# A change to a kernel

A Trainium2 kernel in raw Bass. Each change is traced through the code before it is run; then its result is given, and at the end why.

## The inputs

From the reference program:

~~~python
kernel_name = 'mk_cond_seq_d2_seqx_r4_d7d582'
~~~

The reference program's inputs, by name, type and shape:

~~~text
x: float32 [2, 1024, 256]
cond_1024: float32 [2, 256]
L0_cond_W_mod: float32 [256, 1536]
L0_cond_b_mod: float32 [1536]
L0_cond_W_qkv: float32 [256, 3072]
L0_cond_W_out: float32 [1024, 256]
L0_cond_b_out: float32 [256]
L0_cond_W1: float32 [256, 1024]
L0_cond_b1: float32 [1024]
L0_cond_W2: float32 [1024, 256]
L0_cond_b2: float32 [256]
L1_cond_norm_g: float32 [256]
L1_cond_norm_b: float32 [256]
L1_cond_Wq: float32 [256, 256]
L1_cond_bq: float32 [256]
L1_cond_Wk: float32 [256, 256]
L1_cond_bk: float32 [256]
L1_cond_Wv: float32 [256, 256]
L1_cond_bv: float32 [256]
L1_cond_emb_W: float32 [256, 512]
L1_cond_emb_b: float32 [512]
L1_cond_sn_g: float32 [256]
L1_cond_sn_b: float32 [256]
L1_cond_out_W: float32 [256, 256]
L1_cond_out_b: float32 [256]
~~~

## The kernel

This version passes the check below. Parts that the changes do not touch are left out, as marked.

~~~python
from contextlib import ExitStack
import concourse.bass as bass
from concourse import mybir
F32 = mybir.dt.float32
F32R = mybir.dt.float32r
ACT = mybir.ActivationFunctionType
ALU = mybir.AluOpType
AX = mybir.AxisListType
P = 128
B, T, D = 2, 1024, 256
KD = D // P
TT = T // P
CH = 512
NC = T // CH
TPC = CH // P
HEADS, DH = 16, 64
PAIRS = HEADS // 2
MLP = 1024
MB = MLP // P
H1, DH1 = 16, 16
EPS = 1e-5
MOD_OPS = B * 8
STEPS = NC * TT
ST_CREDIT = STEPS + 1
EXP_CREDIT = 2
PV_CREDIT = STEPS + 4
PRESUM_CREDIT = TT - 1
SUM_CREDIT = 2
DMA_CREDIT = 16
RING_PRO = 6 + 2 + 16
RING_IT = 16 + RING_PRO
RING_B = RING_PRO + (PAIRS - 1) * RING_IT + 16
SMALL_B = 4 * PAIRS
OT_SPLIT = {0: 0, 1: 1, 2: 2, 3: 3, 4: 4, 5: 5, 10: 6}
WO_SPLIT = 6
LAST_SPLIT = 12
VECTOR_ADDS = 13
NORM_STEPS = {9: 0, 11: 1}
LN1_AFTER = 3
SIDE = {
    0: [("max", 1, 0)],
    1: [("max", 1, 1), ("max", 1, 2)],
    2: [("max", 1, 3), ("proj", 0)],
    3: [("max", 1, 4), ("proj", 1)],
    4: [("max", 1, 5), ("max", 1, 6)],
    5: [("max", 1, 7), ("proj", 2)],
    6: [("m", 1), ("proj", 3)],
    7: [("sum", 1), ("proj", 4)],
    8: [("proj", 5)],
    9: [("max", 0, 0), ("max", 0, 1)],
    10: [("max", 0, 2), ("max", 0, 3)],
    11: [("max", 0, 4), ("max", 0, 5)],
    12: [("max", 0, 6), ("max", 0, 7)],
    13: [("m", 0)],
    14: [("vt", 0), ("sum", 0)],
    15: [("vt", 1)],
}
BESIDE_W2 = [("proj", k) for k in (0, 1, 4, 2, 3, 5)] + [("vt", 0), ("vt", 1)]
PROLOGUE = BESIDE_W2 + [("max", 0, u) for u in range(8)] + [("m", 0)]
def small_use(p, item):
    if isinstance(p, int) and (p, item) == (0, ("m", 1)):
        return 1
    if isinstance(p, int) and (p, item) == (PAIRS - 1, ("sum", 0)):
        return p * 4 + 2
    return p * 4 + {("m", 1): 0, ("sum", 1): 1, ("m", 0): 2, ("sum", 0): 3}[item]
LAST_SUM = 9
def side_items(p, s):
    out = []
    for item in SIDE[s]:
        of_next = item[0] in ("proj", "vt") or item[0] in ("max", "m") and item[1] == 0
        if of_next and isinstance(p, int) and p == PAIRS - 1:
            continue
        if item == ("sum", 1) and isinstance(p, int) and p == 0:
            continue
        if item == ("sum", 0) and isinstance(p, int) and p == PAIRS - 1:
            continue
        out.append((of_next,) + item)
    if s == LAST_SUM and isinstance(p, int) and p == PAIRS - 1:
        out.append((False, "sum", 0))
    return out
def wait_alone(eng, sem, value, tick):
    eng.wait_ge(sem, value)
    eng.sem_inc(tick, 1)
def ln_seq(b, k):
    if k == 0:
        return (b - 1) * 4 + 1 if b else 0
    return b * 4 + k + (1 if b < B - 1 else 0)
class Ring:
    def __init__(self, base):
        self.base, self.k = base, 0
    def take(self):
        bank, before = self.k % 2, self.base + self.k // 2
        self.k += 1
        return bank, before
def for_pairs(eng, emit):
    emit(0, 0)
    with eng.Fori(0, (PAIRS - 2) // 2) as two:
        emit(two * 2 + 1, 1)
        emit(two * 2 + 2, 0)
    emit(PAIRS - 1, 1)
def dit_kernel(nc, x, cond, W_mod, b_mod, W_qkv, W_out, b_out, W1, b1, W2, b2,
               norm_g, norm_b, Wq, bq, Wk, bk, Wv, bv, emb_W, emb_b, sn_g, sn_b, out_W, out_b, out):
    with ExitStack() as ctx:
        place = [(nc.sbuf_base + 31) // 32 * 32]
        def at(name, shape, dt, offset):
            return nc.alloc_sbuf_tensor_at(name, shape, dt, offset=offset)
        def sb(name, shape, dt=F32):
            n = 4
            for s in shape[1:]:
                n *= s
            t = at(name, shape, dt, place[0])
            place[0] += (n + 31) // 32 * 32
            return t
        def sem(name):
            return ctx.enter_context(nc.semaphore(name))
# ... lines 116 to 131 left out
        xs = sb("xs", [P, TT, D])
        x_next = at("x_next", [P, TT, D], F32, place[0])
        xnh = sb("xnh", [P, KD, T], F32R)
        xn = at("xn", [P, KD, T], F32, place[0])
        xnl = sb("xnl", [P, KD, T], F32R)
        OT0 = place[0]
        OT = sb("OT", [P, PAIRS, T])
        OTl = at("OTl", [P, PAIRS, T], F32R, OT0)
        KE = at("KE", [P, KD, T], F32, OT0)
        KN = at("KN", [P, TT, D], F32, OT0 + 8192)
        QV = at("QV", [P, TT, 2 * D], F32, OT0 + 16384)
# ... lines 143 to 190 left out
        QT = at("QT", [P, KD, T], F32, k1 + 16384)
        xTh = at("xTh", [P, KD, T], F32R, k1 + 24576)
        Y = at("Y", [P, TT, D], F32, k1 + 24576)
        def qv_of(w):
            return w[:, 0:KD * 2 * D].rearrange("p (k n) -> p k n", k=KD)
        def k_of(w):
            return w[:, KD * 2 * D:KD * 3 * D].rearrange("p (k n) -> p k n", k=KD)
# ... lines 198 to 206 left out
        ps = ctx.enter_context(nc.psum_tensor("ps", [P, 8, 512], F32))
# ... lines 208 to 219 left out
        modps, mod_done, mod_step = sem("modps"), sem("mod_done"), sem("mod_step")
        x_ld, xn_ld = [sem("x_ld0"), sem("x_ld1")], [sem("xn_ld0"), sem("xn_ld1")]
        x_st = sem("x_st")
        stat_done, mv_done, veps_done, rstd_done, xhat_done = (
            sem("stat_done"), sem("mv_done"), sem("veps_done"), sem("rstd_done"), sem("xhat_done"))
        lnT_full, lnT_done, xnh_done, xnl_done = sem("lnT_full"), sem("lnT_done"), sem("xnh_done"), sem("xnl_done")
        w_ld, wh_done, w_done, neg_done = sem("w_ld"), sem("wh_done"), sem("w_done"), sem("neg_done")
# ... lines 227 to 252 left out
        def _(sp):
# ... lines 254 to 260 left out
            def load_w(b, p):
                g = b * PAIRS + p
                sp.wait_ge(w_done, g + 1)
                for k in range(KD):
                    sp.dma_start(wraw[:, k, :, :], wqkv_v[k, :, :, bass.ds(p * P, P)]).then_inc(w_ld, 16)
# ... lines 266 to 278 left out
            def max_rows(b, p, par, c, used):
                sp.wait_ge(small_free, b * SMALL_B + used + 2)
                for h in range(2):
                    sp.dma_start(qm[par][h][DH:DH + 2, c * CH:(c + 1) * CH].bitcast(F32),
                                 mrow[2 * h:2 * h + 2, :].bitcast(F32)).then_inc(m_ld, 16)
# ... lines 284 to 305 left out
            for b in range(B):
                def pair(p, par):
                    last = isinstance(p, int) and p == PAIRS - 1
                    if not last:
                        if not (isinstance(p, int) and p == 0):
                            load_w(b, p + 1)
                        assemble(b, p + 1, 1 - par, 0)
                    elif b < B - 1:
                        load_w(b + 1, 0)
                        sp.wait_ge(vT_done, 2 * (b + 1) * PAIRS + 1)
                        for h in range(2):
                            sp.dma_start(x_next[:, h * 4:h * 4 + 4, :], x_v[b + 1, :, h * 4:h * 4 + 4, :]).then_inc(xn_ld[h], 16)
                    max_rows(b, p, par, 1, small_use(p, ("m", 1)))
                    if not last:
                        assemble(b, p + 1, 1 - par, 1)
                        max_rows(b, p + 1, 1 - par, 0, small_use(p, ("m", 0)))
# ... lines 322 to 347 left out
        def _(pool):
            g_ = nc.gpsimd
            g_.memset(ident[:, :], 0.0).then_inc(mask_a, 1)
            g_.memset(blockdiag[:, :], 1.0).then_inc(mask_a, 1)
            g_.memset(ones[:, :], 1.0).then_inc(mask_a, 1)
            g_.memset(nhalf[:, :], -0.5).then_inc(mask_a, 1)
            pool.wait_ge(mask_a, 4)
            g_.affine_select(out=ident[:, :], in_=ident[:, :], compare_op=ALU.not_equal, fill=1.0, base=0,
                             pattern=[[-1, P]], channel_multiplier=1).then_inc(mask_b, 1)
            bd = blockdiag[:, :].rearrange("p (c l) -> p c l", l=DH1)
            g_.affine_select(out=bd, in_=bd, compare_op=ALU.is_ge, fill=0.0, base=0,
                             pattern=[[-DH1, P // DH1], [0, DH1]], channel_multiplier=1).then_inc(mask_b, 1)
            pool.wait_ge(mask_b, 2)
            g_.affine_select(out=bd, in_=bd, compare_op=ALU.is_ge, fill=0.0, base=DH1 - 1,
                             pattern=[[DH1, P // DH1], [0, DH1]], channel_multiplier=-1).then_inc(consts, 1)
            def minus_ones(par, before):
                for h in range(2):
                    g_.memset(km[par][h][DH:DH + 2, :].bitcast(F32), -1.0).then_inc(neg_done, 1)
                    pool.wait_ge(neg_done, before + h + 1)
            def layer_norm(b, k, halves=(0, 1)):
                for h in halves:
                    n = ln_seq(b, k) * 2 + h
                    hs = slice(h * 4, h * 4 + 4)
                    pool.wait_ge(mv_done, n + 1)
                    g_.tensor_scalar(veps[:, hs], mv[:, hs, 1], EPS, 1.0, ALU.add, ALU.mult).then_inc(veps_done, 1)
                    pool.wait_ge(veps_done, n + 1)
                    g_.tensor_tensor(rstd[:, hs], veps[:, hs], nhalf[:, :], ALU.pow).then_inc(rstd_done, 1)
            def split_w(b, p):
                g = b * PAIRS + p
                pool.wait_ge(w_ld, 32 * (g + 1))
                wait_alone(pool, vT_done, 2 * g + 1, tick)
                g_.tensor_copy(wh[:, :, :, :], wraw[:, :, :, :]).then_inc(wh_done, 1)
                pool.wait_ge(wh_done, g + 1)
                g_.tensor_tensor(wl[:, :, :, :], wraw[:, :, :, :], wh[:, :, :, :].bitcast(F32),
                                 ALU.subtract).then_inc(w_done, 1)
            pool.wait_ge(consts, 1)
            minus_ones(0, 0)
            layer_norm(0, 0)
            split_w(0, 0)
            split_w(0, 1)
            for b in range(B):
                def pair(p, par):
                    if not (isinstance(p, int) and p in (0, PAIRS - 1)):
                        split_w(b, p + 1)
                    elif p == PAIRS - 1 and b < B - 1:
                        split_w(b + 1, 0)
                    g = b * PAIRS + p
                    for s in range(STEPS):
                        c, t = divmod(s, TT)
                        last = isinstance(p, int) and p == PAIRS - 1
                        if last and b < B - 1 and s in NORM_STEPS:
                            pool.wait_ge(presum_done, (g * 2 + 1) * (TT - 1) + min(s, VECTOR_ADDS) - 1 - TT + PRESUM_CREDIT)
                            layer_norm(b + 1, 0, [NORM_STEPS[s]])
                        if last and s >= VECTOR_ADDS:
                            continue
                        if t == 0:
                            pool.wait_ge(sum_full, g * 2 + c - 1 + SUM_CREDIT)
                            continue
                        n = (g * 2 + c) * (TT - 1) + t
                        pool.wait_ge(exp_done, g * STEPS + s + 1 + EXP_CREDIT)
                        if isinstance(p, int) and p == 0 and s == 1:
                            pool.wait_ge(w_done, g + 1 + 1 + 1)
                            minus_ones(1, 2 + 4 * b)
                        if t > 1:
                            pool.wait_ge(presum_done, n - 1 + PRESUM_CREDIT)
                        other = pb[:, (s - 1) % 4, :, :] if t == 1 else acc[:, c, :, :]
                        g_.tensor_tensor(acc[:, c, :, :], other, pb[:, s % 4, :, :],
                                         ALU.add).then_inc(presum_done, 1)
                for_pairs(pool, pair)
                first = b < B - 1
                pool.wait_ge(w1h_done, b + 1)
                g_.tensor_tensor(W1l[:, :, :], W1s[:, :, :], W1h[:, :, :].bitcast(F32), ALU.subtract).then_inc(w1l_done, 1)
                pool.wait_ge(w1l_done, b + 1)
                layer_norm(b, 1, [0])
                pool.wait_ge(w2h_done, b + 1)
                g_.tensor_tensor(W2l[:, :, :], W2s[:, :, :], W2h[:, :, :].bitcast(F32), ALU.subtract).then_inc(w2l_done, 1)
                pool.wait_ge(w2l_done, b + 1)
                layer_norm(b, 1, [1])
                pool.wait_ge(l1h_done, b + 1)
                g_.tensor_tensor(Wqvkl[:, :], Wqvk[:, :], Wqvkh[:, :].bitcast(F32), ALU.subtract).then_inc(l1l_done, 1)
                pool.wait_ge(l1l_done, b + 1)
                layer_norm(b, 2)
                if first:
                    pool.wait_ge(y_full, b * 24 + 16)
                    pool.wait_ge(rstd_done, (ln_seq(b, 2) + 1) * 2)
                    minus_ones(0, 4 + 4 * b)
                    split_w(b + 1, 1)
                layer_norm(b, 3)
        @block.vector
        def _(dve):
            v = nc.vector
            for s, n in ((exp_done, EXP_CREDIT), (pv_done, PV_CREDIT), (st_full, ST_CREDIT),
                         (presum_done, PRESUM_CREDIT), (sum_full, SUM_CREDIT), (asm_ld[0], DMA_CREDIT), (asm_ld[1], DMA_CREDIT),
                         (m_ld, DMA_CREDIT), (ring_free[0], 1), (ring_free[1], 1),
                         (small_free, 1), (mT_full, 1), (o_free, 1), (norm_done, 1), (y_free, 4),
                         (w_done, 1), (vT_done, 1), (qv_done, 4), (ya_done, 2)):
                dve.sem_inc(s, n)
            def first_modulation():
                dve.wait_ge(msa_ps, 1)
                for b in range(B):
                    v.tensor_tensor(mc[:, 0:4, b], ps[:, 0, 0:8].rearrange("p (j b) -> p j b", b=B)[:, :, b],
                                    cols[:, 0:4], ALU.add).then_inc(msa_step, 1)
                dve.wait_ge(msa_step, 2)
                for b in range(B):
                    v.tensor_scalar(affs[:, b, 0, 0, :], mc[:, 2:4, b], 1.0, None, ALU.add).then_inc(msa_done, 1)
                    v.tensor_copy(affs[:, b, 1, 0, :], mc[:, 0:2, b]).then_inc(msa_done, 1)
            def modulation():
                dve.wait_ge(modps, 1)
                for b in range(B):
                    v.tensor_tensor(mc[:, 6:10, b], ps[:, 4, 0:8].rearrange("p (j b) -> p j b", b=B)[:, :, b],
                                    cols[:, 6:10], ALU.add).then_inc(mod_step, 1)
                    v.tensor_tensor(mc[:, 12:16, b], ps[:, 4, 8:16].rearrange("p (j b) -> p j b", b=B)[:, :, b],
                                    cols[:, 12:16], ALU.add).then_inc(mod_step, 1)
                dve.wait_ge(modps, 3)
                for b in range(B):
                    v.tensor_tensor(gates[:, b, 0:2, :], ps[:, 2 + b, :].rearrange("p (g d) -> p g d", g=2),
                                    gb[:, :, :], ALU.add).then_inc(mod_step, 1)
                dve.wait_ge(mod_step, 6)
                for b in range(B):
                    v.tensor_scalar(affs[:, b, 0, 1, :], mc[:, 8:10, b], 1.0, None, ALU.add).then_inc(mod_done, 1)
                    v.tensor_copy(affs[:, b, 1, 1, :], mc[:, 6:8, b]).then_inc(mod_done, 1)
# ... lines 469 to 479 left out
            def tile_statistics(src, t):
                i = v.bn_stats(stat[:, t, :], src[:, t, :])
                if t % 4 == 3:
                    i.then_inc(stat_done, 1)
            def statistics(b, k, h, src=None):
                n = ln_seq(b, k) * 2 + h
                if src is not None:
                    for t in range(h * 4, h * 4 + 4):
                        tile_statistics(src, t)
                dve.wait_ge(stat_done, n + 1)
                for t in range(h * 4, h * 4 + 4):
                    i = v.bn_aggr(mv[:, t, :], stat[:, t, :])
                i.then_inc(mv_done, 1)
            def scale_rows(b, k, h, src):
                n = ln_seq(b, k) * 2 + h
                to = xh_next if k == 0 else xh
                dve.wait_ge(mv_done, n + 1)
                dve.wait_ge(rstd_done, n + 1)
                for t in range(h * 4, h * 4 + 4):
                    i = v.tensor_scalar(to[:, t, :], src[:, t, :], mv[:, t, 0:1], rstd[:, t:t + 1],
                                        ALU.subtract, ALU.mult)
                i.then_inc(xhat_done, 1)
            def residual(b, j0, gate, t):
                j = b * 24 + j0 + t
# ... lines 504 to 512 left out
            def normalise(b, p, c, used):
                g2 = (b * PAIRS + p) * 2 + c
                dve.wait_ge(sum_full, g2 + 1 + SUM_CREDIT)
                dve.wait_ge(norm_done, g2 + 1)
                v.reciprocal(rec[:, :], small_ps).then_inc(small_free, 1)
                dve.wait_ge(small_free, b * SMALL_B + used + 2)
                dve.wait_ge(o_free, g2 + 1 + 1)
                v.tensor_tensor(OT[:, bass.ds(p, 1), c * CH:(c + 1) * CH].rearrange("p o n -> p (o n)"), o_raw[:, :], rec[:, :],
                                ALU.mult).then_inc(norm_done, 1)
            def side(b, p, item, r):
                if item[0] == "proj":
                    k = item[1]
                    bank, before = r.take()
                    if k < 4:
                        dst, lead = (ql, qh) if k % 2 == 0 else (kl, kh)
                        cs = slice((k // 2) * CH, (k // 2 + 1) * CH)
                        dve.wait_ge(lead_done, (b * PAIRS + p) * 4 + k + 1)
                        v.tensor_tensor(dst[:, cs], ring[bank], lead[:, cs].bitcast(F32),
                                        ALU.subtract).then_inc(ring_free[bank], 1)
                        dve.wait_ge(ring_free[bank], before + 2)
                        dve.sem_inc(rest_done, 1)
                elif item[0] == "vt":
                    r.take()
                elif item[0] == "max":
                    taken = []
                    for kc in range(2):
                        bank, before = r.take()
                        taken.append((bank, before))
                        dve.wait_ge(ring_full[bank], before + 1)
                        v.tensor_reduce(mpart[:, item[2], kc:kc + 1], ring[bank], AX.X,
                                        ALU.max).then_inc(ring_free[bank], 1)
                    if item[2] == 7:
                        n = (b * PAIRS + p) * 2 + item[1]
                        for bank, before in taken:
                            dve.wait_ge(ring_free[bank], before + 2)
                        v.tensor_reduce(mx[:, :], mpart[:, :, :], AX.X, ALU.max).then_inc(mx_step, 1)
                        dve.wait_ge(mx_step, 3 * n + 1)
                        dve.wait_ge(mT_full, n + 1)
                        mx_v = mx[:, :].rearrange("p (h t) -> p t h", h=2)
                        v.tensor_copy(ml[:, :, :, 0], mx_v).then_inc(mx_step, 1)
                        dve.wait_ge(mx_step, 3 * n + 2)
                        v.tensor_tensor(ml[:, :, :, 1], mx_v, ml[:, :, :, 0].bitcast(F32),
                                        ALU.subtract).then_inc(mx_step, 1)
            def norm_rest(b, h):
                for k in range(KD):
                    dve.wait_ge(lnT_done, (ln_seq(b, 0) * 2 + h) * 2 + k + 1)
                    cs = slice(h * CH, (h + 1) * CH)
                    v.tensor_tensor(xnl[:, k, cs], xn[:, k, cs], xnh[:, k, cs].bitcast(F32),
                                    ALU.subtract).then_inc(xnl_done, 1)
            def attention_rest(b, p, cs):
                dve.wait_ge(oh_done, b * (PAIRS + 1) + p + (2 if p == PAIRS - 1 and cs.start else 1))
                v.tensor_tensor(OTl[:, p, cs], OT[:, p, cs], OTh[:, p, cs].bitcast(F32), ALU.subtract).then_inc(ol_done, 1)
            def gelu_rest(b, n):
                c, m = divmod(n, MB)
                cs = slice(c * CH, (c + 1) * CH)
                dve.wait_ge(gelu_done, b * 16 + n + 1)
                v.tensor_tensor(OTl[:, m, cs], OT[:, m, cs], OTh[:, m, cs].bitcast(F32), ALU.subtract).then_inc(gl_done, 1)
            def rows_rest(b, k, h):
                for j in range(KD):
                    dve.wait_ge(lnT_done, (ln_seq(b, k) * 2 + h) * 2 + j + 1)
                    cs = slice(h * CH, (h + 1) * CH)
                    v.tensor_tensor(xTl[:, j, cs], xT[:, j, cs], xTh[:, j, cs].bitcast(F32), ALU.subtract).then_inc(xl_done, 1)
            for h in range(2):
                dve.wait_ge(x_ld[h], 16)
                statistics(0, 0, h, xs)
            for h in range(2):
                scale_rows(0, 0, h, xs)
            first_modulation()
            for h in range(2):
                norm_rest(0, h)
            dve.wait_ge(silu_done, 1)
            for b in range(B):
                for k in range(KD):
                    v.tensor_copy(scb[:, b, k, :], sc[:, b, k:k + 1].to_broadcast([P, P])).then_inc(scb_done, 1)
            r = Ring(0)
            for item in PROLOGUE:
                side(0, 0, item, r)
            modulation()
            for b in range(B):
                next_ring = Ring((b + 1) * (RING_B // 2))
                def beside(*wanted):
                    for item in wanted:
                        if b < B - 1:
                            side(b + 1, 0, item, next_ring)
                def pair(p, par):
                    r = Ring(b * (RING_B // 2) + RING_PRO // 2 + p * (RING_IT // 2))
                    for s in range(STEPS):
                        if s >= VECTOR_ADDS and isinstance(p, int) and p == PAIRS - 1:
                            g = b * PAIRS + p
                            n = (g * 2 + 1) * (TT - 1) + s - TT
                            dve.wait_ge(exp_done, g * STEPS + s + 1 + EXP_CREDIT)
                            dve.wait_ge(presum_done, n - 1 + PRESUM_CREDIT)
                            v.tensor_tensor(acc[:, 1, :, :], acc[:, 1, :, :], pb[:, s % 4, :, :], ALU.add).then_inc(presum_done, 1)
                        for of_next, *item in side_items(p, s):
                            if item[0] == "sum":
                                if item[1] == 1:
                                    normalise(b, p - 1, 1, small_use(p, ("sum", 1)))
                                else:
                                    normalise(b, p, 0, small_use(p, ("sum", 0)))
                            else:
                                side(b, p + 1 if of_next else p, item, r)
                        if isinstance(p, int) and p == PAIRS - 1:
                            if b < B - 1 and s in NORM_STEPS:
                                h = NORM_STEPS[s]
                                dve.wait_ge(xn_ld[h], (b + 1) * 16)
                                statistics(b + 1, 0, h, x_next)
                                scale_rows(b + 1, 0, h, x_next)
                            if s == LAST_SPLIT:
                                attention_rest(b, PAIRS - 1, slice(0, CH))
                            if s in OT_SPLIT:
                                attention_rest(b, OT_SPLIT[s], slice(0, T))
                            if s == WO_SPLIT:
                                dve.wait_ge(woh_done, b + 1)
                                v.tensor_tensor(Wol[:, :, :], Wo[:, :, :], Woh[:, :, :].bitcast(F32),
                                                ALU.subtract).then_inc(wol_done, 1)
                for_pairs(dve, pair)
                normalise(b, PAIRS - 1, 1, SMALL_B - 1)
                attention_rest(b, PAIRS - 1, slice(CH, T))
                dve.wait_ge(norm_done, (b + 1) * PAIRS * 2 + 1)
                for h in range(2):
                    dve.wait_ge(x_ld[h], (b + 1) * 16)
                    for t in range(h * 4, h * 4 + 4):
                        if t == 6:
                            rows_rest(b, 1, 0)
                        residual(b, 0, 0, t)
                        dve.wait_ge(resid_done, b * 24 + t + 1)
                        tile_statistics(xs, t)
                    statistics(b, 1, h)
                    scale_rows(b, 1, h, xs)
                if b < B - 1:
                    for h in range(2):
                        norm_rest(b + 1, h)
                for n in range(NC * MB):
                    gelu_rest(b, n)
                    if n == LN1_AFTER:
                        rows_rest(b, 1, 1)
                dve.wait_ge(l1_ld, 96 * b + 96)
                for h in range(2):
                    for t in range(h * 4, h * 4 + 4):
                        if t == 7:
                            rows_rest(b, 2, 0)
                        residual(b, 8, 1, t)
                        dve.wait_ge(resid_done, b * 24 + 8 + t + 1)
                        tile_statistics(xs, t)
                        beside(BESIDE_W2[t])
                    statistics(b, 2, h)
                    scale_rows(b, 2, h, xs)
                def add_bias(t):
                    dve.wait_ge(qv_full, b * 8 + t + 1)
                    v.tensor_tensor(QV[:, t, :], qv_ps[t], qvbias[:, :], ALU.add).then_inc(qv_done, 1)
                def heads_of(h):
                    return QV[:, h * 4:h * 4 + 4, 0:D].rearrange("p t (h d) -> p t h d", d=DH1)
                def of_head(x, h):
                    return x[:, h * 4:h * 4 + 4, :].unsqueeze(3).to_broadcast([P, 4, H1, DH1])
                def less_max(h):
                    q = heads_of(h)
                    dve.wait_ge(qv_done, b * 8 + 4 * h + 4 + 4)
                    v.tensor_reduce(qmx[:, h * 4:h * 4 + 4, :], q, AX.X, ALU.max).then_inc(q_step, 1)
                    dve.wait_ge(q_step, b * 6 + 3 * h + 1)
                    v.tensor_tensor(q, q, of_head(qmx, h), ALU.subtract).then_inc(qsub_done, 1)
                def over_sum(h, before):
                    q = heads_of(h)
                    dve.wait_ge(qexp_done, b * 2 + h + 1)
                    v.tensor_reduce(qsum[:, h * 4:h * 4 + 4, :], q, AX.X, ALU.add).then_inc(q_step, 1)
                    dve.wait_ge(q_step, b * 6 + before + 1)
                    v.reciprocal(qrs[:, h * 4:h * 4 + 4, :], qsum[:, h * 4:h * 4 + 4, :]).then_inc(q_step, 1)
                    dve.wait_ge(q_step, b * 6 + before + 2)
                    v.tensor_tensor(q, q, of_head(qrs, h), ALU.mult).then_inc(q_done, 1)
                add_bias(0)
# ... lines 682 to 708 left out
                for h in range(2):
                    for t in range(4 * h, 4 * h + 4):
                        dve.wait_ge(ya_done, b * 8 + t + 1 + 2)
                        tile_statistics(Y, t)
                    statistics(b, 3, h)
                    scale_rows(b, 3, h, Y)
                    if h == 0:
                        beside(("max", 0, 6), ("max", 0, 7))
# ... lines 717 to 719 left out
        def _(act):
            a = nc.scalar
            act.wait_ge(early_ld, 48)
            a.activation(sc[:, :, :], cT[:, :, :], ACT.Silu).then_inc(silu_done, 1)
            def layer_norm(b, k, func, halves=(0, 1)):
                for h in halves:
                    for j in range(KD):
                        n = (ln_seq(b, k) * 2 + h) * 2 + j
                        cs = slice(h * CH, (h + 1) * CH)
                        act.wait_ge(lnT_full, n + 1)
                        if k == 0:
                            lead = xnh
                        elif k < 3:
                            lead = xTh
                        if k < 3:
                            a.activation(lead[:, j, cs], ps[:, 4 + j, :], func,
                                         bias=affs[:, b, 1, k, j:j + 1], scale=affs[:, b, 0, k, j:j + 1])
                        to = xn[:, j, cs] if k == 0 else xT[:, j, cs]
                        a.activation(to, ps[:, 4 + j, :], func,
                                     bias=affs[:, b, 1, k, j:j + 1], scale=affs[:, b, 0, k, j:j + 1]).then_inc(lnT_done, 1)
            def side(b, p, par, item, r, used):
                g = b * PAIRS + p
                if item[0] == "proj":
                    k = item[1]
                    bank, before = r.take()
                    act.wait_ge(ring_full[bank], before + 1)
                    cs = slice((k // 2) * CH, (k // 2 + 1) * CH)
                    if k == 0:
                        for h in range(2):
                            act.wait_ge(asm_ld[h], g * 96 + DMA_CREDIT)
                    if k < 4:
                        lead = qh if k % 2 == 0 else kh
                        a.copy(lead[:, cs], ring[bank]).then_inc(lead_done, 1)
                    else:
                        c = k - 4
                        a.copy(vT[:, c * CH:(c + 1) * CH], ring[bank]).then_inc(vT_done, 1)
                        act.wait_ge(vT_done, 2 * g + c + 1 + 1)
                        act.sem_inc(ring_free[bank], 1)
                elif item[0] == "vt":
                    c = item[1]
                    bank, before = r.take()
                    act.wait_ge(ring_full[bank], before + 1)
                    if c == 0:
                        act.wait_ge(pv_done, g * STEPS + PV_CREDIT - STEPS)
                    a.copy(vn[par][:, c * 4:c * 4 + 4, :],
                           ring[bank].rearrange("p (t n) -> p t n", n=P)).then_inc(ring_free[bank], 1)
                elif item[0] == "max":
                    r.take()
                    r.take()
                elif item[0] == "m":
                    n = g * 2 + item[1]
                    act.wait_ge(mT_full, n + 1 + 1)
                    act.wait_ge(m_ld, 32 * n + DMA_CREDIT)
                    a.copy(mrow[:, :], small_ps[0:4, :]).then_inc(small_free, 1)
            def attention_lead(b, p, cs):
                last_half = p == PAIRS - 1 and cs.stop == CH
                act.wait_ge(norm_done, (b * PAIRS + p) * 2 + (1 if last_half else 2) + 1)
                a.copy(OTh[:, p, cs], OT[:, p, cs]).then_inc(oh_done, 1)
            def take_output(b, p, c):
                g = b * PAIRS + p
                act.wait_ge(pv_done, g * STEPS + (c + 1) * TT + PV_CREDIT)
                act.wait_ge(norm_done, g * 2 + c + 1)
                a.copy(o_raw[:, :], o_ps).then_inc(o_free, 1)
            act.wait_ge(msa_done, 4)
            layer_norm(0, 0, ACT.Identity)
            r = Ring(0)
            for item in PROLOGUE:
                side(0, 0, 0, item, r, 0)
            act.wait_ge(mod_done, MOD_OPS)
            for b in range(B):
                next_ring = Ring((b + 1) * (RING_B // 2))
                def beside(*wanted):
                    for item in wanted:
                        if b < B - 1:
                            side(b + 1, 0, 0, item, next_ring, 0)
                def pair(p, par):
                    r = Ring(b * (RING_B // 2) + RING_PRO // 2 + p * (RING_IT // 2))
                    g = b * PAIRS + p
                    for s in range(STEPS):
                        S = g * STEPS + s
                        act.wait_ge(st_full, S + 1 + ST_CREDIT)
                        act.wait_ge(pv_done, S - 3 + PV_CREDIT)
                        c, t = divmod(s, TT)
                        done = (g * 2 + c) * (TT - 1) + t - 4 if t > 4 else \
                            (g * 2 + c) * (TT - 1) + 1 if t == 4 else (g * 2 + c - 1) * (TT - 1) + t + 4
                        act.wait_ge(presum_done, done + PRESUM_CREDIT)
                        a.activation(pb[:, s % 4, :, :], st[s % 2], ACT.Exp, scale=DH ** -0.5).then_inc(exp_done, 1)
                        if s == 0 and not (isinstance(p, int) and p == 0):
                            take_output(b, p - 1, 1)
                        if s == TT:
                            take_output(b, p, 0)
                        for of_next, *item in side_items(p, s):
                            if item[0] != "sum":
                                side(b, p + 1 if of_next else p, 1 - par if of_next else par, item, r, 0)
                        if isinstance(p, int) and p == PAIRS - 1:
                            if s == LAST_SPLIT:
                                attention_lead(b, PAIRS - 1, slice(0, CH))
                            if s in OT_SPLIT:
                                attention_lead(b, OT_SPLIT[s], slice(0, T))
                            if s == WO_SPLIT:
                                for h in range(2):
                                    act.wait_ge(asm_ld[h], (b + 1) * PAIRS * 96 + DMA_CREDIT)
                                act.wait_ge(wo_ld, 16)
                                a.copy(Woh[:, :, :], Wo[:, :, :]).then_inc(woh_done, 1)
                for_pairs(act, pair)
                take_output(b, PAIRS - 1, 1)
                attention_lead(b, PAIRS - 1, slice(CH, T))
                act.wait_ge(w1_ld, 16 * (b + 1))
                a.copy(W1h[:, :, :], W1s[:, :, :]).then_inc(w1h_done, 1)
                if b < B - 1:
                    layer_norm(b + 1, 0, ACT.Identity)
                act.wait_ge(w2_ld, 16 * (b + 1))
                a.copy(W2h[:, :, :], W2s[:, :, :]).then_inc(w2h_done, 1)
                layer_norm(b, 1, ACT.Identity, [0])
                for n in range(NC * MB):
                    c, m = divmod(n, MB)
                    act.wait_ge(h_full, b * 16 + n + 1)
                    cs = slice(c * CH, (c + 1) * CH)
                    a.activation(OTh[:, m, cs], ps[:, m % 4, :], ACT.Gelu, bias=b1c[:, m:m + 1])
                    a.activation(OT[:, m, cs], ps[:, m % 4, :], ACT.Gelu,
                                 bias=b1c[:, m:m + 1]).then_inc(gelu_done, 1)
                    if n == LN1_AFTER:
                        layer_norm(b, 1, ACT.Identity, [1])
                act.wait_ge(l1_ld, 96 * (b + 1))
                a.copy(Wqvkh[:, :], Wqvk[:, :]).then_inc(l1h_done, 1)
                beside(*BESIDE_W2[:7])
                layer_norm(b, 2, ACT.Identity, [0])
                beside(BESIDE_W2[7])
                layer_norm(b, 2, ACT.Identity, [1])
                def query_exp(h):
                    act.wait_ge(qsub_done, b * 2 + h + 1)
                    a.activation(QV[:, h * 4:h * 4 + 4, 0:D], QV[:, h * 4:h * 4 + 4, 0:D], ACT.Exp).then_inc(qexp_done, 1)
                query_exp(0)
                for h in range(KD):
                    act.wait_ge(kb_step, b * 6 + h * 3 + 3)
                    a.activation(KE[:, h, :], ps[:, 2 * h:2 * h + 2, :].rearrange("p c n -> p (c n)"), ACT.Exp,
                                 bias=knb[:, h:h + 1], accum_out=ksum[:, h:h + 1]).then_inc(ke_done, 1)
                query_exp(1)
                for h in range(KD):
                    for c in range(2):
                        act.wait_ge(kn_full, b * 4 + h * 2 + c + 1)
                        a.copy(KN[:, c * 4:c * 4 + 4, h * P:(h + 1) * P],
                               ps[:, 2 * h + c, :].rearrange("p (t n) -> p t n", n=P)).then_inc(kn_done, 1)
                for c in range(2):
                    for h in range(KD):
                        act.wait_ge(qt_full, b * 4 + c * 2 + h + 1)
                        a.copy(QT[:, h, c * CH:(c + 1) * CH], ps[:, 4 + h, :]).then_inc(qt_done, 1)
                for t in range(TT):
                    act.wait_ge(ya_full, b * 8 + t + 1)
                    a.copy(Y[:, t, :], ps[:, 2 + t % 2, 0:D]).then_inc(ya_done, 1)
                layer_norm(b, 3, ACT.Silu)
                beside(*[("max", 0, u) for u in range(8)], ("m", 0))
        @block.tensor
        def _(pe):
            mm = nc.tensor.matmul
            def modulation_columns(bank, columns):
                for n, j in enumerate(columns):
                    w = Wm if j < 12 else We
                    col = (j if j < 12 else j - 12) * P
                    at_col = 2 * n
                    for k in range(KD):
                        i = mm(ps[:, bank, at_col:at_col + 2], w[:, k, col:col + P], sc[:, :, k], start=(k == 0), stop=(k == KD - 1))
                return i
            def gates_of(b):
                for n, first in ((0, 2 * D), (1, 5 * D)):
                    for k in range(KD):
                        i = mm(ps[:, 2 + b, n * D:(n + 1) * D], scb[:, b, k, :], Wm[:, k, first:first + D],
                               start=(k == 0), stop=(k == KD - 1))
                i.then_inc(modps, 1)
            def layer_norm(b, k, h):
                n = ln_seq(b, k) * 2 + h
                pe.wait_ge(xhat_done, n + 1)
                if n:
                    pe.wait_ge(lnT_done, 2 * n)
                rows_of = xh_next if k == 0 else xh
                for j in range(KD):
                    for t in range(4):
                        i = nc.tensor.transpose(ps[:, 4 + j, t * P:(t + 1) * P],
                                                rows_of[:, h * 4 + t, j * P:(j + 1) * P], ident[:, :])
                    i.then_inc(lnT_full, 1)
            def side(b, p, par, item, r):
                g = b * PAIRS + p
                if item[0] == "proj":
                    k = item[1]
                    s = k % 2 if k < 4 else 2
                    c = k // 2 if k < 4 else k - 4
                    if k == 0:
                        pe.wait_ge(w_done, g + 1 + 1)
                    bank, before = r.take()
                    pe.wait_ge(ring_free[bank], before + 1)
                    cs = slice(c * CH, (c + 1) * CH)
                    n = 0
                    for kin in range(KD):
                        for w, xx in ((wh, xnh), (wh, xnl), (wl, xnh)):
                            i = mm(ring[bank], w[:, kin, s, :], xx[:, kin, cs], start=(n == 0), stop=(n == 5))
                            n += 1
                    i.then_inc(ring_full[bank], 1)
                elif item[0] == "vt":
                    c = item[1]
                    bank, before = r.take()
                    pe.wait_ge(ring_free[bank], before + 1)
                    pe.wait_ge(vT_done, 2 * g + c + 1 + 1)
                    for t in range(4):
                        n = c * 4 + t
                        i = nc.tensor.transpose(ring[bank][:, t * P:(t + 1) * P], vT[:, n * P:(n + 1) * P], ident[:, :])
                    i.then_inc(ring_full[bank], 1)
                elif item[0] == "max":
                    c, u = item[1], item[2]
                    h, t = divmod(u, TPC)
                    qs = slice(c * CH + t * P, c * CH + (t + 1) * P)
                    if c == 0 and t == 0:
                        pe.wait_ge(asm_ld[h], (g + 1) * 96 + DMA_CREDIT)
                    for kc in range(2):
                        bank, before = r.take()
                        ks = slice(kc * CH, (kc + 1) * CH)
                        pe.wait_ge(ring_free[bank], before + 1)
                        mm(ring[bank], qq[par][h][:, qs], kk[par][h][:, ks], start=True, stop=False)
                        mm(ring[bank], qm[par][h][0:DH, qs], km[par][h][0:DH, ks], start=False,
                           stop=True).then_inc(ring_full[bank], 1)
                elif item[0] == "m":
                    n = g * 2 + item[1]
                    pe.wait_ge(mx_step, 3 * (n + 1))
                    for t in range(TPC):
                        i = nc.tensor.transpose(small_ps[0:4, t * P:(t + 1) * P],
                                                ml[:, t, :, :].bitcast(F32).rearrange("p h a -> p (h a)"), ident[:, :])
                    i.then_inc(mT_full, 1)
            def row_sums(b, p, c, used):
                g2 = (b * PAIRS + p) * 2 + c
                pe.wait_ge(presum_done, (g2 + 1) * (TT - 1) + PRESUM_CREDIT)
                pe.wait_ge(small_free, b * SMALL_B + used + 1)
                for h in range(2):
                    i = mm(small_ps[h * DH:(h + 1) * DH, :], ones[:, :], acc[:, c, h, :], start=True, stop=True)
                i.then_inc(sum_full, 1)
            def pv(b, p, par, s):
                S = (b * PAIRS + p) * STEPS + s
# ... lines 955 to 962 left out
            def product(b, j0, t, terms, n):
                j = b * 24 + j0 + t
                pe.wait_ge(y_free, j + 1)
                for k in range(n):
                    for lhs, rhs in terms:
                        i = mm(y_ps[t % 4], lhs[:, k, t * P:(t + 1) * P], rhs[:, k, :],
                               start=(k == 0 and lhs is terms[0][0] and rhs is terms[0][1]),
                               stop=(k == n - 1 and lhs is terms[-1][0]))
                i.then_inc(y_full, 1)
            def of_parts(xh_, xl_, wh_, wl_):
                return ((xh_, wh_), (xh_, wl_), (xl_, wh_))
# ... lines 974 to 976 left out
            modulation_columns(0, range(4)).then_inc(msa_ps, 1)
            layer_norm(0, 0, 0)
            layer_norm(0, 0, 1)
            r = Ring(0)
            for item in PROLOGUE:
# ... lines 982 to 994 left out
            for b in range(B):
                next_ring = Ring((b + 1) * (RING_B // 2))
                def beside(*wanted):
                    for item in wanted:
                        if b < B - 1:
                            side(b + 1, 0, 0, item, next_ring)
                def pair(p, par):
                    g = b * PAIRS + p
                    r = Ring(b * (RING_B // 2) + RING_PRO // 2 + p * (RING_IT // 2))
                    for s in range(STEPS):
                        c, t = divmod(s, TT)
                        S = g * STEPS + s
                        if isinstance(p, int) and p == 0 and s == 1:
                            if b == 0:
                                pe.wait_ge(mod_step, 6)
                            else:
                                pe.wait_ge(y_free, b * 24 + 4)
                        if t == 0:
                            pe.wait_ge(m_ld, (g * 2 + c + 1) * 32 + DMA_CREDIT)
                        pe.wait_ge(exp_done, S - 1 + EXP_CREDIT)
                        ks, qs = slice(t * P, (t + 1) * P), slice(c * CH, (c + 1) * CH)
                        for h in range(2):
                            mm(st[s % 2][:, h, :], kk[par][h][:, ks], qq[par][h][:, qs], start=True, stop=False)
                            i = mm(st[s % 2][:, h, :], km[par][h][0:DH + 2, ks], qm[par][h][0:DH + 2, qs],
                                   start=False, stop=True)
                        i.then_inc(st_full, 1)
                        items = side_items(p, s)
                        for n, (of_next, *item) in enumerate(items + [(False, "pv")]):
                            if n == (0 if items and items[0][1] == "m" else min(1, len(items))):
                                if s > 0:
                                    pv(b, p, par, s - 1)
                                elif not isinstance(p, int) or p > 0:
                                    pv(b, p - 1, 1 - par, STEPS - 1)
                            if item == ["pv"]:
                                continue
                            if item == ["sum", 1]:
                                row_sums(b, p - 1, 1, small_use(p, ("sum", 1)))
                            elif item == ["sum", 0]:
                                row_sums(b, p, 0, small_use(p, ("sum", 0)))
                            else:
                                if item[0] == "m":
                                    pe.wait_ge(small_free, b * SMALL_B + small_use(p, tuple(item)) + 1)
                                side(b, p + 1 if of_next else p, 1 - par if of_next else par, item, r)
                    if isinstance(p, int) and p == 0:
                        pe.wait_ge(neg_done, 4 + 4 * b)
                for_pairs(pe, pair)
                pv(b, PAIRS - 1, 1, STEPS - 1)
                pe.wait_ge(wol_done, b + 1)
                for t in range(TT):
                    if t in (0, 4):
                        pe.wait_ge(ol_done, (b + 1) * (PAIRS + 1) - (1 if t == 0 else 0))
                    product(b, 0, t, of_parts(OTh, OTl, Woh, Wol), PAIRS)
                    if t == 0:
                        row_sums(b, PAIRS - 1, 1, SMALL_B - 1)
                    if t == 2:
                        pe.wait_ge(o_free, (b + 1) * PAIRS * 2 + 1)
                        pe.wait_ge(small_free, (b + 1) * SMALL_B + 1)
                    if b < B - 1 and t in (2, 3):
                        layer_norm(b + 1, 0, t - 2)
                    if t == 6:
                        layer_norm(b, 1, 0)
                pe.wait_ge(w1l_done, b + 1)
                for c in range(NC):
                    pe.wait_ge(xl_done, b * 8 + 2 * c + 2)
                    for m in range(MB):
                        n = c * MB + m
                        if n < 4:
                            pe.wait_ge(y_free, b * 24 + 4 + n + 1 + 4)
                        else:
                            pe.wait_ge(gelu_done, b * 16 + n - 3)
                        for k in range(KD):
                            for x, w in of_parts(xTh, xTl, W1h, W1l):
                                i = mm(ps[:, m % 4, :], w[:, k, m * P:(m + 1) * P], x[:, k, c * CH:(c + 1) * CH],
                                       start=(k == 0 and w is W1h and x is xTh), stop=(k == KD - 1 and x is xTl))
                        i.then_inc(h_full, 1)
                        if n == LN1_AFTER:
                            layer_norm(b, 1, 1)
                pe.wait_ge(w2l_done, b + 1)
                if b < B - 1:
                    pe.wait_ge(xnl_done, (b + 1) * 4 + 4)
                for t in range(TT):
                    if t < 4:
                        pe.wait_ge(gelu_done, b * 16 + 12 + t + 1)
                    if t % TPC == 0:
                        pe.wait_ge(gl_done, b * 16 + 8 + 8 * (t // TPC))
                    product(b, 8, t, of_parts(OTh, OTl, W2h, W2l), MB)
                    beside(BESIDE_W2[t])
                    if t == 6:
                        layer_norm(b, 2, 0)
                def keys(c):
                    for h in range(KD):
                        for k in range(KD):
                            for x, w in of_parts(xTh, xTl, Wqvkh, Wqvkl):
                                i = mm(ps[:, 2 * h + c, :], k_of(w)[:, k, h * P:(h + 1) * P], x[:, k, c * CH:(c + 1) * CH],
                                       start=(k == 0 and w is Wqvkh and x is xTh), stop=(k == KD - 1 and x is xTl))
                        if c == NC - 1:
                            i.then_inc(kt_full, 1)
                def queries_values(t):
                    if t < 4:
                        pe.wait_ge(y_free, b * 24 + 12 + t + 1 + 4)
                    elif t >= 6:
                        pe.wait_ge(qv_done, b * 8 + t - 2 + 1 + 4)
                    for k in range(KD):
                        for x, w in of_parts(xTh, xTl, Wqvkh, Wqvkl):
                            i = mm(qv_ps[t], x[:, k, t * P:(t + 1) * P], qv_of(w)[:, k, :],
                                   start=(k == 0 and w is Wqvkh and x is xTh), stop=(k == KD - 1 and x is xTl))
                    i.then_inc(qv_full, 1)
                def queries_transposed(c):
                    for h in range(KD):
                        for t in range(4):
                            n = c * 4 + t
                            i = nc.tensor.transpose(ps[:, 4 + h, t * P:(t + 1) * P], QV[:, n, h * P:(h + 1) * P], ident[:, :])
                        i.then_inc(qt_full, 1)
# ... lines 1108 to 1112 left out
                queries_values(3)
                layer_norm(b, 2, 1)
                pe.wait_ge(qv_done, b * 8 + 3 + 4)
                keys(0)
# ... lines 1117 to 1153 left out
                for h in range(2):
                    layer_norm(b, 3, h)
                    if h == 0:
                        beside(("max", 0, 7))
                    pe.wait_ge(lnT_done, ln_seq(b, 3) * 4 + 2 * (h + 1))
                    if h == 1 and b < B - 1:
                        pe.wait_ge(small_free, (b + 1) * SMALL_B + 1)
# ... lines 1161 to 1166 left out
N_CONST_DMAS = 16
_INS = ['x', 'cond_1024', 'L0_cond_W_mod', 'L0_cond_b_mod', 'L0_cond_W_qkv', 'L0_cond_W_out', 'L0_cond_b_out',
# ... lines 1169 to 1171 left out
_OUTS = [((2, 1024, 256), 'float32')]
def kernel(**inputs):
# ... lines 1174 to 1179 left out
    for name in _INS:
        a = _np.ascontiguousarray(inputs[name])
        arrays[f"in_{name}_dram"] = a
        args.append(nc.dram_tensor(f"in_{name}_dram", a.shape, _mybir.dt.from_np(a.dtype), kind="ExternalInput").ap())
    for i, (shape, dtype) in enumerate(_OUTS):
        dt = _mybir.dt.from_np(_np.dtype(dtype))
        args.append(nc.dram_tensor(f"out_{i}_dram", shape, dt, kind="ExternalOutput").ap())
# ... lines 1187 to 1191 left out
~~~

## The check

Each version is built for the chip and then run in the instruction-level simulator with its race detector on. The run must end, and the outputs must be finite and agree with the reference within bounds. A version can fail by a data race, a semaphore race, a deadlock, NaN or inf, wrong values, a read of memory that it has not written, or a refusal by the build. The simulator fills memory that was never written with NaN and refuses most reads of bytes that still belong to an earlier tile.

## Change 1, to the kernel above

~~~diff
--- before.py
+++ after.py
@@ -32,10 +32,10 @@
 RING_B = RING_PRO + (PAIRS - 1) * RING_IT + 16
 SMALL_B = 4 * PAIRS
 OT_SPLIT = {0: 0, 1: 1, 2: 2, 3: 3, 4: 4, 5: 5, 10: 6}
-WO_SPLIT = 6
+WO_SPLIT = 5
 LAST_SPLIT = 12
 VECTOR_ADDS = 13
-NORM_STEPS = {9: 0, 11: 1}
+NORM_STEP = 10
 LN1_AFTER = 3
 SIDE = {
     0: [("max", 1, 0)],
@@ -395,9 +395,9 @@
                     for s in range(STEPS):
                         c, t = divmod(s, TT)
                         last = isinstance(p, int) and p == PAIRS - 1
-                        if last and b < B - 1 and s in NORM_STEPS:
+                        if last and b < B - 1 and s == NORM_STEP:
                             pool.wait_ge(presum_done, (g * 2 + 1) * (TT - 1) + min(s, VECTOR_ADDS) - 1 - TT + PRESUM_CREDIT)
-                            layer_norm(b + 1, 0, [NORM_STEPS[s]])
+                            layer_norm(b + 1, 0, [0])
                         if last and s >= VECTOR_ADDS:
                             continue
                         if t == 0:
@@ -415,6 +415,8 @@
                                          ALU.add).then_inc(presum_done, 1)
                 for_pairs(pool, pair)
                 first = b < B - 1
+                if first:
+                    layer_norm(b + 1, 0, [1])
                 pool.wait_ge(w1h_done, b + 1)
                 g_.tensor_tensor(W1l[:, :, :], W1s[:, :, :], W1h[:, :, :].bitcast(F32), ALU.subtract).then_inc(w1l_done, 1)
                 pool.wait_ge(w1l_done, b + 1)
@@ -594,6 +596,11 @@
                     for item in wanted:
                         if b < B - 1:
                             side(b + 1, 0, item, next_ring)
+                def first_norm_of_next(h):
+                    if b < B - 1:
+                        dve.wait_ge(xn_ld[h], (b + 1) * 16)
+                        statistics(b + 1, 0, h, x_next)
+                        scale_rows(b + 1, 0, h, x_next)
                 def pair(p, par):
                     r = Ring(b * (RING_B // 2) + RING_PRO // 2 + p * (RING_IT // 2))
                     for s in range(STEPS):
@@ -612,11 +619,8 @@
                             else:
                                 side(b, p + 1 if of_next else p, item, r)
                         if isinstance(p, int) and p == PAIRS - 1:
-                            if b < B - 1 and s in NORM_STEPS:
-                                h = NORM_STEPS[s]
-                                dve.wait_ge(xn_ld[h], (b + 1) * 16)
-                                statistics(b + 1, 0, h, x_next)
-                                scale_rows(b + 1, 0, h, x_next)
+                            if s == NORM_STEP:
+                                first_norm_of_next(0)
                             if s == LAST_SPLIT:
                                 attention_rest(b, PAIRS - 1, slice(0, CH))
                             if s in OT_SPLIT:
@@ -628,6 +632,7 @@
                 for_pairs(dve, pair)
                 normalise(b, PAIRS - 1, 1, SMALL_B - 1)
                 attention_rest(b, PAIRS - 1, slice(CH, T))
+                first_norm_of_next(1)
                 dve.wait_ge(norm_done, (b + 1) * PAIRS * 2 + 1)
                 for h in range(2):
                     dve.wait_ge(x_ld[h], (b + 1) * 16)
@@ -827,6 +832,7 @@
                 act.wait_ge(w1_ld, 16 * (b + 1))
                 a.copy(W1h[:, :, :], W1s[:, :, :]).then_inc(w1h_done, 1)
                 if b < B - 1:
+                    act.wait_ge(xhat_done, (ln_seq(b + 1, 0) + 1) * 2)
                     layer_norm(b + 1, 0, ACT.Identity)
                 act.wait_ge(w2_ld, 16 * (b + 1))
                 a.copy(W2h[:, :, :], W2s[:, :, :]).then_inc(w2h_done, 1)
@@ -1049,8 +1055,8 @@
                     if t == 2:
                         pe.wait_ge(o_free, (b + 1) * PAIRS * 2 + 1)
                         pe.wait_ge(small_free, (b + 1) * SMALL_B + 1)
-                    if b < B - 1 and t in (2, 3):
-                        layer_norm(b + 1, 0, t - 2)
+                    if b < B - 1 and t in (2, 4):
+                        layer_norm(b + 1, 0, t // 4)
                     if t == 6:
                         layer_norm(b, 1, 0)
                 pe.wait_ge(w1l_done, b + 1)
~~~

### Trace

1. Hunks in order.
 - Constants: `WO_SPLIT` 6→5; `NORM_STEPS = {9: 0, 11: 1}` becomes `NORM_STEP = 10`.
 - Pool, last pair: one `layer_norm(b + 1, 0, [0])` at s=10 (mv, veps, rstd columns 0..3).
 - Pool, after `for_pairs`: `layer_norm(b + 1, 0, [1])`, columns 4..7, before `w1h_done`.
 - DVE: helper `first_norm_of_next(h)`; half 0 at s=10, half 1 after the last `attention_rest` (x_next, stat, mv, xh_next; xn_ld, stat_done, mv_done, rstd_done, xhat_done).
 - ACT: new wait on `xhat_done` before `layer_norm(b + 1, 0, ...)`.
 - PE: the transposes move from t=2,3 to t=2,4, into banks 4 and 5.

2. Sequence numbers. `ln_seq(1, 0)` is 1 and `ln_seq(0, 1)` is 2. For next-batch halves 0 and 1, n=2 and n=3; then `layer_norm(0, 1)` has n=4 and 5. DVE issues n=2 at s=10, n=3 after the loop, and n=4 inside the residual loop. Pool issues n=2, 3, 4, 5 in the same order. The `mv_done` targets 3, 4, 5 and `rstd_done` targets 3, 4, 5 therefore match. `tile_statistics` increments `stat_done` once per four tiles, so value 4 belongs to n=3. The counts agree.

3. Can s=10 lock Pool and DVE? Pool waits for `presum_done` at (7*2+1)*7 + 10-1-8 + 7 = 113 with b=0. Its own add at s=9 is n=105+1=106, which brings the value, with credit 7, to 113. It then waits for `mv_done` 3. DVE must first pass s=9, where `normalise(b, 7, 0, ...)` needs `sum_full` 14+1+2=17. PE emits those row sums at s=9 from half-0 presums, which Pool finished at s=7. `o_free` 16 comes from `take_output` on ACT at s=8. PE's scores at s=9 need only `exp_done` through s=7. None needs a Pool add beyond s=9, so there is no cycle. DVE then needs `rstd_done` 3, which Pool supplies before its s=10 add.

4. Half 1 after the loop. Pool has no add after s=12 in the last pair and goes straight to the `mv_done` 4 wait. DVE reaches its statistics after `normalise(b, 7, 1, ...)` and `attention_rest(..., slice(CH, T))`. The first needs row sums from PE, issued after product t=0. The second needs ACT's `attention_lead`, which precedes the new ACT wait. Product t=0 needs `ol_done` 8: seven `OT_SPLIT` parts plus one at s=12. DVE gave all eight inside the loop. Pool does not reach `w1h_done` before `layer_norm(b + 1, 0, [1])`, and DVE does not need w1 for half 1. No cycle is visible.

5. Does the ACT wait close on itself? ACT waits for `xhat_done` (1+1)*2=4. DVE reaches 4 through step 4, using only ACT work already issued: `take_output`, `attention_lead`. PE at t=2 waits for `xhat_done` 3 and `lnT_done` 4, both available, then signals `lnT_full` 6. ACT half 0 raises `lnT_done` to 6. PE at t=4 first runs product 4: `ol_done` 9 and `y_free` 5. The former is given before half 1's statistics on DVE; the latter comes from residual 0, after half 1, with `y_full` 1 already present. Then PE needs `xhat_done` 4 and `lnT_done` 6; ACT half 1 raises it to 8.

6. At t=6 PE waits for `xhat_done` 5 and `lnT_done` 8. The fifth xhat follows residuals 0..3, which need products 0..3 only. Product 6 needs `y_free` 7, meaning residual 2. DVE's `rows_rest(b, 1, 0)` before residual 6 waits for `lnT_done` 9 and 10. ACT produces them after W2h and the t=6 transposes; PE need not have residual 6 for those, since product 6 asks only for `y_free` 7. The chain ends without a circle, as far as printed lines show.

7. Overlay question: `x_next = at("x_next", ..., place[0])` stands just before `xnh = sb("xnh", ...)`, so both own the same 8192 bytes per partition. x_next half 1 is bytes 4096..8191; xnh[:, 1, 0:512] is bytes 4096..6143. ACT's half-0 write with j=1 would overwrite x_next half 1 while DVE may still read it, because PE's half-0 transposes require only `xhat_done` 3. The added `act.wait_ge(xhat_done, 4)` sits before either ACT write. The increment hangs on the last `tensor_scalar` of half 1, and the Trainium skill's PSUM page says engine-attached updates fire on instruction completion; VectorE's queue is strict FIFO and the earlier reads precede it. The overlay is closed.

8. xn shares xnl's bytes, not x_next's, and is written by ACT after the same wait. `norm_rest(b + 1, h)` waits for `lnT_done` 5..8, all produced before ACT's W2h. The load of x_next still waits for `vT_done` 17 with b=0, and `xn_ld[1]` 16 is still awaited before half 1 is read.

9. xh_next stays live until the t=4 transposes. Could DVE writes to xh destroy it, if they shared an address? The placement is left out. With equal layout, xh half 0 is written after residual 3 (`y_full` 4), which comes after the t=2 transposes in PE order; xh half 1 needs `y_full` 8, after the t=4 transposes. Thus even that overlay would be ordered. Many other overlays and SP's W1 and W2 loads are not printed, so no finding can rest on them.

10. mv, stat and rstd reuse. DVE's n=4 statistics write columns 0..3; Pool's read of them for n=2 ended before `rstd_done` 3, which DVE awaited. For columns 4..7 the n=5 writes follow DVE's wait for `rstd_done` 4. Pool's rstd write for n=5 needs `mv_done` 6, after DVE finished n=3 with its xhat increment in FIFO order; the same engine's later increments come behind it.

11. PSUM banks 4 and 5. At t=2 PE still waits for `o_free` 17 and `small_free` 33 before the first transposes. The half-1 transposes wait for `lnT_done` 6, so ACT's reads of half 0 are over. t=6 waits for 8. No bank is shared with an open ACT read there.

12. `WO_SPLIT` 5. ACT waits for both `asm_ld` at 8*96+16=784, which is also PE's condition before `max` of pair 7, in pair 6 at s=9. It is met before s=5 of pair 7. `wo_ld` is unchanged. DVE's Wol waits for `woh_done` 1 at the same s. At s=5 DVE's last `max` item precedes the split, so ACT's s=6 `m` item, which needs `mT_full`, cannot be held by it. Woh's address is left out, but a buffer it reuses from assembly is protected by the retained waits.

13. For b=1 the helper, Pool's two calls, ACT's wait and PE's call are all guarded by `b < B - 1`. No printed `NORM_STEPS` reference remains. Operands and shapes are those of the former calls.

14. Weighing: no fault was found. The riskiest new access is DVE's late read of x_next half 1 against ACT's xnh write; `act.wait_ge(xhat_done, (ln_seq(b + 1, 0) + 1) * 2)` closes it. The residual doubt is an unseen overlay of xh_next or Woh. The forecast is a pass.

Verdict before the run: it passes the check (chance of passing: 87 in 100).

### Result

The version passed the check.

## Why change 1 passed

A near version failed with a data race:

~~~text
RaceCondition: Single-core race (core 0)
WRITE(xnh_65) without proper synchronization with prior op READ(x_next_64) which is DVE instruction #454, but this WRITE is only synchronized with DVE instructions through #452.
Prior Instruction I-2087 : DVE BNStats wait:S[xn_ld1]>=16 out=[dt.float32@stat_59_set+24:[[48, 128], [1, 6]]] in=[dt.float32@x_next_64_set+1024:[[2048, 128], [1, 256]]] 
Current Instruction I-4249 : ACT Activation wait:S[lnT_full]>=6 out=[dt.float32r@xnh_65_set+1024:[[2048, 128], [1, 512]]] in=[dt.float32@ps_set+2560:[[4096, 128], [1, 512]], dt.float32@affs_54_set+25:[[32, 128], [1, 1]], dt.float32@affs_54_set+17:[[32, 128], [1, 1]], 0] func=ActivationFunctionType.Identity 
~~~

From that version to this one:

~~~diff
--- before.py
+++ after.py
@@ -833,4 +833,5 @@
                 a.copy(W1h[:, :, :], W1s[:, :, :]).then_inc(w1h_done, 1)
                 if b < B - 1:
+                    act.wait_ge(xhat_done, (ln_seq(b + 1, 0) + 1) * 2)
                     layer_norm(b + 1, 0, ACT.Identity)
                 act.wait_ge(w2_ld, 16 * (b + 1))
~~~

The change moves `first_norm_of_next(1)` behind the last `normalise` and `attention_rest`. `x_next` and `xnh` start at the same `place[0]` and fill the same 8192 bytes per partition. ACT's half-0 write with j=1, `xnh[:, 1, 0:512]`, covers bytes 4096 to 6143, where half 1 of `x_next` begins.

PE's half-0 transposes ask only for `xhat_done` 3. They can raise `lnT_full` to 6 while DVE still reads half 1. The near version's message shows this pair: the ACT activation with `S[lnT_full]>=6` writes `xnh` at +1024 elements, and the DVE BNStats reads `x_next` at +1024. ACT was ordered with DVE only through #452 and the read is #454. #452 is likely the multiply behind `norm_done`.

The sole differing line, `act.wait_ge(xhat_done, (ln_seq(b + 1, 0) + 1) * 2)`, waits for 4. That is the increment on half 1's last `tensor_scalar`, after every `x_next` read. In the old kernel half 1 ran at s=11, so ACT's `norm_done` wait in the last `attention_lead` already covered it.

The deciding rule, that a write needs proper synchronization with a prior op's read of the same bytes, comes from the message; the overlay comes from the code.

The trace in hindsight. The forecast was right. Step 7 decided it: it named the overlay, the j=1 write and the closing wait, the same pair as in the near version's message. Step 5 rightly shows that the wait does not close on itself.

Step 12 is false in part: it says of both `asm_ld` that 784 is PE's condition "in pair 6 at s=9". That holds for `asm_ld[0]`, with `("max", 0, 0)`. `asm_ld[1]` is awaited for u=4, `("max", 0, 4)`, at s=11. Both still come before s=5 of pair 7, so its conclusion stands.

Step 9 rested on unseen placement of `xh_next` and the partly hidden `residual`; step 12 rested on Woh's unseen address. The pass settles both doubts for the simulator only; a chip was not run.

To carry over. When a read of an overlaid buffer is moved later, check that the engine overwriting those bytes waits for the last moved read. A wait for the half it is about to process may not cover the other half.
